# A change to a kernel

A Trainium2 kernel in raw Bass. Each change is traced through the code before it is run; then its result is given, and at the end why.

## The inputs

From the reference program:

~~~python
kernel_name = 'mk_adaln_d1_jaxref_r8_09cd5b'
_drawn_inputs = setup_inputs
def setup_inputs(seed: int=0):
    np.random.seed(seed)
    _w = jnp.asarray
    def _L0_attn_setup():
        import jax, jax.numpy as jnp
        import numpy as np
        D = 128
        key = jax.random.key(seed)
        ks = jax.random.split(key, 7)
        s = 1.0 / np.sqrt(D)
        return {'x': jax.random.normal(ks[0], (4, 256, D), dtype=jnp.float32), 'Wq': jax.random.uniform(ks[1], (D, D), jnp.float32, -s, s), 'bq': jax.random.uniform(ks[2], (D,), jnp.float32, -s, s), 'Wk': jax.random.uniform(ks[3], (D, D), jnp.float32, -s, s), 'bk': jax.random.uniform(ks[4], (D,), jnp.float32, -s, s), 'Wv': jax.random.uniform(ks[5], (D, D), jnp.float32, -s, s), 'bv': jax.random.uniform(ks[6], (D,), jnp.float32, -s, s)}
    _L0_attn_in = _L0_attn_setup()
    def _L0_ffn_setup():
        import jax, jax.numpy as jnp
        import numpy as np
        EMBED_DIM = 128
        HIDDEN_DIM = 512
        NUM_EXPERTS = 8
        TOP_K = 2
        key = jax.random.key(seed)
        ks = jax.random.split(key, 4)
        std1 = float(np.sqrt(2.0 / EMBED_DIM))
        std2 = float(np.sqrt(2.0 / HIDDEN_DIM))
        x = jax.random.normal(ks[0], (1, 256, EMBED_DIM), dtype=jnp.float32)
        w_router = jax.random.normal(ks[1], (EMBED_DIM, NUM_EXPERTS), dtype=jnp.float32) * 0.02
        w1 = jax.random.normal(ks[2], (NUM_EXPERTS, EMBED_DIM, HIDDEN_DIM), dtype=jnp.float32) * std1
        b1 = jnp.zeros((NUM_EXPERTS, HIDDEN_DIM), dtype=jnp.float32)
        w2 = jax.random.normal(ks[3], (NUM_EXPERTS, HIDDEN_DIM, EMBED_DIM), dtype=jnp.float32) * std2
        b2 = jnp.zeros((NUM_EXPERTS, EMBED_DIM), dtype=jnp.float32)
        return {'x': x, 'w_router': w_router, 'w1': w1, 'b1': b1, 'w2': w2, 'b2': b2}
    _L0_ffn_in = _L0_ffn_setup()
    _L0_c = _w((lambda *s: np.random.randn(*s).astype(np.float32) * 0.05)(4, 128))
    _L0_wmod = _w((lambda *s: np.random.randn(*s).astype(np.float32) * 0.05)(128, 6 * 128) * 128 ** (-0.5))
    _d = {'L0_attn_x': _L0_attn_in['x'], 'L0_attn_Wq': _L0_attn_in['Wq'], 'L0_attn_bq': _L0_attn_in['bq'], 'L0_attn_Wk': _L0_attn_in['Wk'], 'L0_attn_bk': _L0_attn_in['bk'], 'L0_attn_Wv': _L0_attn_in['Wv'], 'L0_attn_bv': _L0_attn_in['bv'], 'L0_ffn_w_router': _L0_ffn_in['w_router'], 'L0_ffn_w1': _L0_ffn_in['w1'], 'L0_ffn_b1': _L0_ffn_in['b1'], 'L0_ffn_w2': _L0_ffn_in['w2'], 'L0_ffn_b2': _L0_ffn_in['b2'], 'L0_c': _L0_c, 'L0_wmod': _L0_wmod}
    _x0 = _d['L0_attn_x']
    _d['L0_attn_x'] = jax.random.normal(jax.random.fold_in(jax.random.key(seed), 1), (4, 1024, 128), dtype=_x0.dtype)
    del _x0
    return _d
def setup_inputs(seed=0):
    import zlib
    import numpy as np
    out = dict(_drawn_inputs(seed))
    spreads = {'L0_ffn_b1': (0.0, 0.8), 'L0_ffn_b2': (0.0, 0.8)}
    factors = {'L0_attn_bq': 3.924, 'L0_attn_bk': 8.0, 'L0_attn_bv': 3.66}
    for name, (base, spread) in spreads.items():
        noise = np.random.default_rng([zlib.crc32(name.encode()), seed]).standard_normal(out[name].shape)
        drawn = base * np.exp(spread * noise) if base else spread * noise
        out[name] = jnp.asarray(drawn.astype(out[name].dtype))
    for name, factor in factors.items():
        out[name] = (out[name] * factor).astype(out[name].dtype)
    return out
~~~

## The kernel

This version passes the check below. Parts that the changes do not touch are left out, as marked.

~~~python
from contextlib import ExitStack
import concourse.bass as bass
from concourse import mybir
ALU = mybir.AluOpType
ACT = mybir.ActivationFunctionType
AX = mybir.AxisListType
F32 = mybir.dt.float32
F32R = mybir.dt.float32r
I32 = mybir.dt.int32
U32 = mybir.dt.uint32
P = 128
D = 128
B = 4
SEQ = 1024
TPB = SEQ // P
NT = B * TPB
GQ = 4
NG = NT // GQ
E = 8
HID = 512
HB = HID // P
TOPK = 2
HALVES = 2
HT = NT // HALVES
TILES = (HT * P * TOPK + E * (P - 1)) // P
TILES += TILES % 2
ROW = D + 2
PAIRS = NT * P * TOPK
NSLOT = HALVES * TILES * P
EPS = 1e-5
THR = HT
ROUNDS_A = {2: ("P", 0), 3: ("P", 2), 4: ("P", 3), 5: ("P", 4), 6: ("P", 5), 7: ("P", 7)}
ROUNDS_B = {0: ("G", 2), 1: ("G", 0), 2: ("P", 1), 3: ("G", 1), 4: ("G", 2), 5: ("G", 0), 6: ("P", 6), 7: ("G", 1)}
MODS = {(0, "a"): 0, (0, "b"): 1, (1, "a"): 2, (1, "b"): 3}
TAIL = {NT + 1: (None, ("G", NG - 2, 0)), NT + 2: (None, ("G", NG - 1, 0)),
        NT + 3: (("G", NG - 2, 1), ("G", NG - 2, 2)), NT + 4: (("G", NG - 1, 1), ("G", NG - 1, 2))}
STEPS = NT + 5
ROUTE0 = HT + 8
NBUF = 4
ALL_TILES = HALVES * TILES
CHUNK = 4
NCHUNK = NT // CHUNK
def rounds_of(i, where):
    if i > NT:
        return TAIL[i]["ab".index(where)]
    if where == "a" and i == ROUTE0 + 2:
        return ("R", 0, 0)
    if (i, where) in MODS:
        return ("M", MODS[i, where], 0)
    r = (ROUNDS_A if where == "a" else ROUNDS_B).get(i % TPB)
    if r is None:
        return None
    kind, n = r
    if kind == "P":
        b = i // TPB + 1
        return ("P", b, n) if b < B else None
    last = {0: 9, 1: 11, 2: 12}[n]
    if (i - last) % GQ or i < last:
        return None
    return ("G", (i - last) // GQ, n)
def parts_of(i):
    if i == NT + 1:
        return [(NG - 1, n) for n in range(4)]
    return [((i - 5) // GQ, (i - 5) % GQ)] if 5 <= i <= NT else []
def all_rounds():
    order = [("P", 0, n) for n in range(8)]
    for i in range(STEPS):
        order += [r for r in (rounds_of(i, "a"), rounds_of(i, "b")) if r]
    return order + [("R", 1, 0)]
def schedule():
    order = [("attend", i) for i in range(NT + 3)]
    order += [("tile", -1), ("tile", 0), ("attend", NT + 3), ("tile", 1), ("tile", 2), ("attend", NT + 4)]
    for t in range(3, ALL_TILES + 1):
        order.append(("tile", t))
        if t % 2 and 5 <= t < 5 + 2 * ROUTE_STAGES:
            order.append(("route", (t - 5) // 2))
        n, rest = divmod(t - TILES - 8, 6)
        if rest == 0 and 0 <= n < NCHUNK // HALVES:
            order.append(("chunk", n))
    return order + [("chunk", n) for n in range(NCHUNK // HALVES, NCHUNK)]
ROUTE_STAGES = 7
def build(nc, x, Wq, bq, Wk, bk, Wv, bv, w_router, w1, b1, w2, b2, c, wmod, out):
    NTH = {r: n for n, r in enumerate(all_rounds())}
    ORDER = schedule()
    with ExitStack() as ctx:
        def sb(name, shape, dt=F32):
            return ctx.enter_context(nc.sbuf_tensor(name, shape, dt))
        def sem(name):
            return ctx.enter_context(nc.semaphore(name))
        ps_s = ctx.enter_context(nc.psum_tensor("ps_s", [P, 2, SEQ], F32))
        ps_t = ctx.enter_context(nc.psum_tensor("ps_t", [P, TPB, P], F32))
        ps_o = ctx.enter_context(nc.psum_tensor("ps_o", [P, GQ * P], F32))
        ps_m = ctx.enter_context(nc.psum_tensor("ps_m", [P, GQ * P], F32))
        ident = sb("ident", [P, P])
        before = sb("before", [P, P])
# ... lines 96 to 101 left out
        x_sb = sb("x_sb", [P, NT, D])
# ... lines 103 to 111 left out
        mod_b = sb("mod_b", [P, B, 3, D])
# ... lines 113 to 129 left out
        v_sb = sb("v_sb", [P, 2, TPB, D])
        nmax = sb("nmax", [P, NT])
        rsum = sb("rsum", [P, NT])
        rinv = sb("rinv", [P, NT])
        probs = sb("probs", [P, 2, SEQ])
        pT = sb("pT", [P, 2, TPB, GQ * P])
# ... lines 136 to 140 left out
        h2 = sb("h2", [P, NT, ROW])
# ... lines 142 to 149 left out
        top_w = sb("top_w", [P, NT, 8])
# ... lines 151 to 163 left out
        slot_i = sb("slot_i", [P, HALVES, TOPK, HT], I32)
# ... lines 165 to 177 left out
        yy = pT[:, 1].rearrange("p a b -> p (a b)").rearrange("p (n t kd) -> p n t kd", n=4, t=CHUNK)
# ... lines 179 to 181 left out
        slots_dram = nc.dram_tensor("slots", (NSLOT, ROW), F32, kind="Internal").ap()
        y_dram = nc.dram_tensor("pairs", (PAIRS + NSLOT, D), F32, kind="Internal").ap()
        S = {n: sem(n) for n in (
            "ident_ready w_loaded x_loaded c_loaded wmod_loaded w1_loaded w2_loaded bias_loaded "
            "mod_mm mod_ready c_exp_ready c_silu_ready wT_mm wT_hi_ready wT_lo_ready "
            "var1_ready rstd1_ready var2_ready rstd2_ready z1_ready dve_chain pool_chain act_chain "
            "m_filled m_freed h_hi_ready h_lo_ready qk_hi qk_lo v_ready "
            "scores max_ready exp_ready turned copied pv_part o_scaled h2_ready "
            "h2T_ready logits_ready route_sub route_exp route_hot route_slots route_tiles blank_ready "
            "slots_blank scattered_0 scattered_1 x_in_0 x_in_1 x_in_2 x_in_3 xT_mm xT_ready hid_mm tile_weights gelu_ready "
            "y_mm y_ready dst_ready y_out_0 y_out_1 y_out_2 y_out_3 y_in_0 y_in_1 y_in_2 y_in_3 combined out_done").split()}
        def s(name):
            return S[name]
        x_t = x.rearrange("b (t p) d -> p (b t) d", p=P)
        out_t = out.rearrange("b (t p) d -> p (b t) d", p=P)
        y_pairs = y_dram[0:PAIRS].rearrange("(t p k) d -> p t (k d)", p=P, k=TOPK)
        def ps_h(t):
            return ps_s[:, t % 2, 0:HID]
        def ps_x(t):
            return ps_s[:, t % 2, 512:512 + P]
        def ps_y(t):
            return ps_t[:, t % 2 * 4]
        def bank_of(r):
            kind, who, n = r
            if kind != "P" or who or n == 0:
                return ps_m[:]
            if n <= 4:
                return ps_s[:, (n - 1) // 2, (n - 1) % 2 * 512:(n - 1) % 2 * 512 + 512]
            return {5: ps_t[:, 4:8].rearrange("p a b -> p (a b)"), 6: ps_o[:],
                    7: ps_t[:, 0:4].rearrange("p a b -> p (a b)")}[n]
        def load_expert(eng, t):
            return eng.value_load(tile_i[0:1, t:t + 1], min_val=0, max_val=E - 1)
        block = ctx.enter_context(nc.Block())
        @block.sync
        def _(sp):
            for b in range(B):
                sp.dma_start(x_sb[:, b * TPB:(b + 1) * TPB], x_t[:, b * TPB:(b + 1) * TPB]).then_inc(s("x_loaded"), 16)
                if b == 0:
                    for h, w in enumerate((Wq, Wk, Wv)):
                        sp.dma_start(w_raw[:, h], w).then_inc(s("w_loaded"), 16)
                    sp.dma_start(wmod_sb, wmod.rearrange("k (j f) -> k j f", j=6)).then_inc(s("wmod_loaded"), 16)
                sp.wait_ge(s("x_loaded"), 16 * (b + 1))
            sp.dma_start(w2_sb[:], w2.rearrange("e (j p) d -> p e j d", p=P)).then_inc(s("w2_loaded"), 16)
            sp.wait_ge(s("blank_ready"), 1)
            sp.dma_start(slots_dram.rearrange("(p t) r -> p t r", p=P),
                         blank[:].rearrange("p (o r) -> p o r", o=1).to_broadcast([P, ALL_TILES, ROW])).then_inc(s("slots_blank"), 16)
            sp.dma_start(w1_sb[:], w1.rearrange("e k h -> k e h")).then_inc(s("w1_loaded"), 16)
            sp.dma_start(b2_bc[:], b2.rearrange("(o e) d -> o (e d)", o=1).to_broadcast([P, E * D])).then_inc(s("bias_loaded"), 16)
            sp.dma_start(b1_cols[:], b1.rearrange("e (j p) -> p (e j)", p=P), allow_slow_non_contiguous=True).then_inc(s("bias_loaded"), 16)
            def load_tile(t):
                if t % TILES == 0:
                    sp.wait_ge(s(f"scattered_{t // TILES}"), 16 * TOPK * HT)
                if t >= NBUF:
                    sp.wait_ge(s("xT_mm"), t - NBUF + 1)
                    sp.wait_ge(s("dst_ready"), t - NBUF + 1)
                sp.dma_start(xs[:, t % NBUF], slots_dram[t * P:(t + 1) * P]).then_inc(s(f"x_in_{t % NBUF}"), 16)
            def load_pairs(half):
                n_out = (half + 1) * TILES // NBUF
                for u in range(NBUF):
                    sp.wait_ge(s(f"y_out_{u}"), 16 * n_out)
                for n in range(4):
                    if half:
                        sp.wait_ge(s("combined"), n + 1)
                    else:
                        sp.wait_ge(s("pv_part"), NT)
                    a = half * HT + n * CHUNK
                    sp.dma_start(yy[:, n], y_pairs[:, a:a + CHUNK]).then_inc(s(f"y_in_{n}"), 16)
            def store(n):
                sp.wait_ge(s("combined"), n + 1)
                sp.dma_start(out_t[:, n * CHUNK:(n + 1) * CHUNK], x_sb[:, n * CHUNK:(n + 1) * CHUNK]).then_inc(s("out_done"), 16)
            for t in range(NBUF - 1):
                load_tile(t)
            for what, n in ORDER:
                if what == "tile" and 0 <= n < ALL_TILES - NBUF + 1:
                    load_tile(n + NBUF - 1)
                if what == "tile" and n == TILES + 4:
                    load_pairs(0)
                if what == "tile" and n > TILES + 10 and (n - TILES - 10) % 6 == 0 and (n - TILES - 10) // 6 <= 4:
                    store((n - TILES - 10) // 6 - 1)
            load_pairs(1)
            for n in range(4, NCHUNK):
                store(n)
            sp.wait_ge(s("out_done"), 16 * NCHUNK)
        @block.gpsimd
        def _(pool):
            chain = [0]
            def link(ins):
                chain[0] += 1
                ins.then_inc(s("pool_chain"), 1)
                pool.wait_ge(s("pool_chain"), chain[0])
            nc.gpsimd.memset(ident[:], 0.0).then_inc(s("pool_chain"), 1)
            nc.gpsimd.memset(before[:], 0.0).then_inc(s("pool_chain"), 1)
            nc.gpsimd.memset(ones[:], 1.0).then_inc(s("pool_chain"), 1)
            nc.gpsimd.memset(keep[:], 1.0).then_inc(s("pool_chain"), 1)
            chain[0] = 4
            pool.wait_ge(s("pool_chain"), 4)
            nc.gpsimd.affine_select(out=ident[:], in_=ident[:], compare_op=ALU.not_equal, fill=1.0, base=0,
                                    pattern=[[-1, P]], channel_multiplier=1).then_inc(s("ident_ready"), 1)
# ... lines 280 to 290 left out
            link(nc.gpsimd.memset(mhalf[:], -0.5))
            nc.gpsimd.memset(blank[:, D + 1:D + 2], -1.0).then_inc(s("blank_ready"), 1)
            def power(rstd, var):
                return nc.gpsimd.tensor_tensor(rstd, var, mhalf[:], ALU.pow)
            def rstd1_of(b, n):
                pool.wait_ge(s("var1_ready"), 2 * b + n + 1)
                power(rstd1[:, n * GQ:(n + 1) * GQ], var1[:, n * GQ:(n + 1) * GQ]).then_inc(s("rstd1_ready"), 1)
            def rstd2_of(g):
                pool.wait_ge(s("var2_ready"), g + 1)
                power(rstd2[:], var2[:]).then_inc(s("rstd2_ready"), 1)
            def h_low(b, n):
                k = 2 * b + n
                pool.wait_ge(s("h_hi_ready"), k + 1)
                nc.gpsimd.tensor_tensor(h_lo[:, n * 512:(n + 1) * 512], h_f[:], h_hi[:, n * 512:(n + 1) * 512].bitcast(F32),
                                        ALU.subtract).then_inc(s("h_lo_ready"), 1)
            def scatter(half, a, n):
                if a == 0:
                    pool.wait_ge(s("route_slots"), half + 1)
                    if half == 0:
                        pool.wait_ge(s("slots_blank"), 16)
                for t in range(a, a + n):
                    for k in range(TOPK):
                        nc.gpsimd.indirect_dma_start(
                            out=slots_dram, out_offset=bass.IndirectOffsetOnAxis(ap=slot_i[:, half, k, t:t + 1], axis=0),
                            in_=h2[:, half * HT + t], in_offset=None).then_inc(s(f"scattered_{half}"), 16)
            def attend(i):
                if i % TPB < 2 and i // TPB + 1 < B:
                    rstd1_of(i // TPB + 1, i % TPB)
                for where in "ab":
                    r = rounds_of(i, where)
                    if r and r[0] == "P" and r[2] < 2:
                        h_low(r[1], r[2])
                    if r and r[0] == "G" and r[2] == 0:
                        rstd2_of(r[1])
                if ROUTE0 + 2 <= i < ROUTE0 + 10:
                    scatter(0, 2 * (i - ROUTE0 - 2), 2)
            def send(t):
                u = t % NBUF
                pool.wait_ge(s("y_ready"), t + 1)
                nc.gpsimd.indirect_dma_start(
                    out=y_dram, out_offset=bass.IndirectOffsetOnAxis(ap=dst_i[:, u, 0:1], axis=0),
                    in_=y_sb[:, u], in_offset=None).then_inc(s(f"y_out_{u}"), 16)
            rstd1_of(0, 0)
            rstd1_of(0, 1)
            h_low(0, 0)
            h_low(0, 1)
            route_end = 5 + 2 * (ROUTE_STAGES - 1)
            for what, n in ORDER:
                if what == "attend":
                    attend(n)
                if what == "tile" and n >= 1:
                    send(n - 1)
                    if route_end + 1 <= n < route_end + 1 + HT:
                        scatter(1, n - route_end - 1, 1)
        @block.scalar
        def _(act):
            act.dma_start(cT[:], c.rearrange("b k -> k b"), allow_slow_non_contiguous=True).then_inc(s("c_loaded"), 16)
            act.dma_start(b_cols[:, 0:1], bq.rearrange("(d o) -> d o", o=1)).then_inc(s("c_loaded"), 16)
            act.dma_start(b_cols[:, 1:2], bk.rearrange("(d o) -> d o", o=1)).then_inc(s("c_loaded"), 16)
            act.dma_start(bv_bc[:], bv.rearrange("(o d) -> o d", o=1).to_broadcast([P, D])).then_inc(s("c_loaded"), 16)
            act.dma_start(wr_sb[:], w_router).then_inc(s("c_loaded"), 16)
            act.wait_ge(s("c_loaded"), 80)
            nc.scalar.activation(c_exp[:], cT[:], ACT.Exp, scale=-1.0).then_inc(s("c_exp_ready"), 1)
            act.wait_ge(s("wT_mm"), 1)
            nc.scalar.activation(wT_hi[:].rearrange("p a b -> p (a b)"), ps_o[:, 0:3 * D], ACT.Copy).then_inc(s("wT_hi_ready"), 1)
            def round_of(r):
                kind, who, n = r
                if kind == "P" and n < 2:
                    act.wait_ge(s("m_freed"), NTH[r] + 1)
                    if who >= 1:
                        act.wait_ge(s("m_filled"), NTH[("P", who - 1, 7)] + 1)
                    nc.scalar.activation(h_hi[:, n * 512:(n + 1) * 512], h_f[:], ACT.Copy).then_inc(s("h_hi_ready"), 1)
                if kind == "P" and 2 <= n < 6:
                    act.wait_ge(s("m_filled"), NTH[r] + 1)
                    t_hi = (q_hi, k_hi)[(n - 2) // 2]
                    col = (n % 2) * 512
                    nc.scalar.activation(t_hi[:, who % 2, col:col + 512], bank_of(r), ACT.Identity,
                                         bias=b_cols[:, (n - 2) // 2:(n - 2) // 2 + 1]).then_inc(s("qk_hi"), 1)
                if kind == "G" and n == 1:
                    act.wait_ge(s("m_filled"), NTH[r] + 1)
                    act.wait_ge(s("h_lo_ready"), 2 * min(B, (GQ * who + 9) // TPB + 2))
                    nc.scalar.activation(h2T[:], ps_m[:], ACT.Copy).then_inc(s("m_freed"), 1)
            def scale_output(g):
                act.wait_ge(s("pv_part"), 4 * (g + 1))
                if g >= 1:
                    act.wait_ge(s("m_filled"), NTH[("G", g - 1, 0)] + 1)
                nc.scalar.activation(oT[:], ps_o[:], ACT.Copy,
                                     scale=mod_a[:, 2, g * GQ // TPB:g * GQ // TPB + 1]).then_inc(s("o_scaled"), 1)
            def attend(i):
                if i >= 9 and (i - 9) % GQ == 0:
                    scale_output((i - 9) // GQ)
                if rounds_of(i, "a"):
                    round_of(rounds_of(i, "a"))
                if i < NT:
                    act.wait_ge(s("max_ready"), i + 1)
                    if i >= 2:
                        act.wait_ge(s("turned"), i - 1)
                    nc.scalar.activation(probs[:, i % 2], ps_s[:, i % 2], ACT.Exp, bias=nmax[:, i:i + 1],
                                         accum_out=rsum[:, i:i + 1]).then_inc(s("exp_ready"), 1)
                if 1 <= i <= NT:
                    j = i - 1
                    act.wait_ge(s("turned"), j + 1)
                    if j // GQ >= 2 and j % GQ == 0:
                        act.wait_ge(s("pv_part"), 4 * (j // GQ - 1))
                    q = j % GQ
                    nc.scalar.activation(pT[:, j // GQ % 2, :, q * P:(q + 1) * P], ps_t[:], ACT.Copy).then_inc(s("copied"), 1)
                if i == NT + 1:
                    scale_last()
                if rounds_of(i, "b"):
                    round_of(rounds_of(i, "b"))
                if i == ROUTE0:
                    route_exp(0)
            def scale_last():
                scale_output(NG - 1)
            def route_exp(half):
                act.wait_ge(s("route_sub"), half + 1)
                nc.scalar.activation(r_exp[:], r_sub[:], ACT.Exp).then_inc(s("route_exp"), 1)
            def tile(t):
                if 0 <= t < ALL_TILES:
                    act.wait_ge(s("tile_weights"), t + 1)
                    act.wait_ge(s("hid_mm"), t + 1)
                    if t >= 2:
                        act.wait_ge(s("y_mm"), t - 1)
                    for j in range(HB):
                        ins = nc.scalar.activation(gT[:, t % 2, j * P:(j + 1) * P], ps_h(t)[:, j * P:(j + 1) * P],
                                                   ACT.Gelu_apprx_tanh, bias=b1_t[:, t % 2, j:j + 1])
                    ins.then_inc(s("gelu_ready"), 1)
            for n in range(8):
                round_of(("P", 0, n))
            for what, n in ORDER:
                if what == "attend":
                    attend(n)
                if what == "tile":
                    tile(n)
                if what == "route" and n == 1:
                    route_exp(1)
        @block.vector
        def _(dve):
            chain = [0]
            def link(ins):
                chain[0] += 1
                ins.then_inc(s("dve_chain"), 1)
                dve.wait_ge(s("dve_chain"), chain[0])
# ... lines 434 to 460 left out
            def clamp(g, sgn):
                link(nc.vector.tensor_scalar(sgn, g, 0.0, 2.0, ALU.is_ge, ALU.mult))
                link(nc.vector.scalar_tensor_tensor(g, g, -1.0, g, ALU.mult, ALU.max))
                link(nc.vector.tensor_scalar(g, g, 0.25, None, ALU.max))
                nc.vector.scalar_tensor_tensor(g, sgn, -1.0, g, ALU.add, ALU.mult).then_inc(s("mod_ready"), 1)
# ... lines 466 to 486 left out
            def round_of(r):
                kind, who, n = r
                if kind == "P" and n < 2:
                    dve.wait_ge(s("m_filled"), NTH[r] + 1)
                    if 2 * who + n >= 1:
                        dve.wait_ge(s("h_lo_ready"), 2 * who + n)
                    if who >= 1 and n == 0 and ("G", 2 * who - 5, 2) in NTH:
                        dve.wait_ge(s("m_filled"), NTH[("G", 2 * who - 5, 2)] + 1)
                    nc.vector.tensor_scalar(h_f[:], bank_of(r), mod_a[:, 1, who:who + 1], mod_a[:, 0, who:who + 1],
                                            ALU.mult, ALU.add).then_inc(s("m_freed"), 1)
                if kind == "P" and 2 <= n < 6:
                    dve.wait_ge(s("qk_hi"), 4 * who + n - 1)
                    w = (n - 2) // 2
                    t_hi, t_lo = ((q_hi, q_lo), (k_hi, k_lo))[w]
                    col = (n % 2) * 512
                    nc.vector.scalar_tensor_tensor(t_lo[:, who % 2, col:col + 512], bank_of(r), b_cols[:, w:w + 1],
                                                   t_hi[:, who % 2, col:col + 512].bitcast(F32),
                                                   ALU.add, ALU.subtract).then_inc(s("m_freed"), 1)
                if kind == "P" and n >= 6:
                    dve.wait_ge(s("m_filled"), NTH[r] + 1)
                    a = (n - 6) * GQ
                    nc.vector.tensor_tensor(v_sb[:, who % 2, a:a + GQ], bank_of(r).rearrange("p (a b) -> p a b", a=GQ),
                                            bv_bc[:].rearrange("p (o d) -> p o d", o=1).to_broadcast([P, GQ, D]),
                                            ALU.add).then_inc(s("m_freed"), 1)
                if kind == "R":
                    dve.wait_ge(s("m_filled"), NTH[r] + 1)
                    m = ps_m[:, 0:2 * HT * E].rearrange("p (w t e) -> p w t e", w=2, e=E)
                    nc.vector.tensor_copy(pos[:], m[:, 0])
                    nc.vector.tensor_copy(totals[:], m[:, 1].rearrange("p t e -> p e t")).then_inc(s("m_freed"), 1)
                    dve.wait_ge(s("m_freed"), NTH[r] + 1)
                if kind == "M":
                    dve.wait_ge(s("m_filled"), NTH[r] + 1)
                    m = ps_m[:, 0:3 * D].rearrange("p (j f) -> p j f", j=3)
                    nc.vector.tensor_copy(mod_b[:, who, 0], m[:, 0])
                    nc.vector.tensor_scalar(mod_b[:, who, 1], m[:, 1], 1.0, None, ALU.add)
                    nc.vector.tensor_copy(mod_b[:, who, 2], m[:, 2]).then_inc(s("m_freed"), 1)
                    dve.wait_ge(s("m_freed"), NTH[r] + 1)
                    clamp(mod_b[:, who, 2], sgn_b[:])
                    dve.wait_ge(s("mod_ready"), 2 + who)
                if kind == "G" and n == 0:
                    a = who * GQ
                    link(nc.vector.reciprocal(rinv[:, a:a + GQ], rsum[:, a:a + GQ]))
                    dve.wait_ge(s("m_filled"), NTH[r] + 1)
                    for t in range(a, a + GQ):
                        ins = nc.vector.scalar_tensor_tensor(x_sb[:, t], ps_m[:, (t - a) * P:(t - a + 1) * P], rinv[:, t:t + 1],
                                                             x_sb[:, t], ALU.mult, ALU.add)
                    ins.then_inc(s("m_freed"), 1)
                    dve.wait_ge(s("m_freed"), NTH[r] + 1)
                    for t in range(a, a + GQ):
                        ins = nc.vector.bn_stats(stats[:, t - a], x_sb[:, t])
# ... lines 537 to 541 left out
                    link(ins)
                    nc.vector.tensor_scalar(var2[:], mv2[:, :, 1], EPS, None, ALU.add).then_inc(s("var2_ready"), 1)
                if kind == "G" and n == 2:
                    dve.wait_ge(s("m_filled"), NTH[r] + 1)
# ... lines 546 to 548 left out
            def bc_t(ap):
                return ap.rearrange("p (t o) -> p t o", o=1).to_broadcast([P, HT, E])
# ... lines 551 to 594 left out
                    nc.vector.tensor_copy(slot_i[:, half], slot_f[:]).then_inc(s("route_slots"), 1)
# ... lines 596 to 603 left out
            def attend(i):
                if i < NT:
                    dve.wait_ge(s("scores"), i + 1)
                    nc.vector.tensor_reduce(nmax[:, i:i + 1], ps_s[:, i % 2], AX.X, ALU.max, negate=True).then_inc(s("max_ready"), 1)
                if i % TPB in (1, 2) and i // TPB + 1 < B:
                    ln1_rows(i // TPB + 1, i % TPB - 1)
                if rounds_of(i, "a"):
                    round_of(rounds_of(i, "a"))
                if i % TPB < 2 and i // TPB + 1 < B:
                    ln1_stats(i // TPB + 1, i % TPB)
                before_last = rounds_of(i - 1, "b") if i else None
                if before_last and before_last[0] == "G" and before_last[2] == 0:
                    ln2_rows(before_last[1])
                if rounds_of(i, "b"):
                    round_of(rounds_of(i, "b"))
                if ROUTE0 <= i < ROUTE0 + 3:
                    for stage in ((0, 1), (2,), (3, 4, 5, 6))[i - ROUTE0]:
                        route(0, stage)
            expert = {}
            def tile(t):
                if t == -1:
                    dve.wait_ge(s("bias_loaded"), 32)
                    dve.wait_ge(s("w1_loaded"), 16)
                if t + 1 < ALL_TILES:
                    v, w = (t + 1) % 2, (t + 1) % NBUF
                    dve.wait_ge(s("xT_mm"), t + 2)
                    if t >= 1:
                        dve.wait_ge(s("hid_mm"), t)
                    nc.vector.tensor_copy(xT[:, v], ps_x(t + 1)).then_inc(s("xT_ready"), 1)
                    nc.vector.tensor_scalar(dst_f[:, t + 1:t + 2], xs[:, w, D + 1:D + 2], tile_e[:, t + 1:t + 2],
                                            xs[:, w, D:D + 1], ALU.is_equal, ALU.add).then_inc(s("dst_ready"), 1)
                if t + 1 < ALL_TILES:
                    e = expert[t + 1] = load_expert(dve, t + 1)
                    nc.vector.tensor_copy(w1_t[:, v], w1_sb[:].rearrange("p e h -> p (e h)")[:, bass.ds(e * HID, HID)])
                    if t >= 1:
                        dve.wait_ge(s("gelu_ready"), t)
                    nc.vector.tensor_copy(b1_t[:, v], b1_cols[:, bass.ds(e * HB, HB)]).then_inc(s("tile_weights"), 1)
                if t >= 1:
                    u = (t - 1) % NBUF
                    dve.wait_ge(s("dst_ready"), t)
                    if t - 1 >= NBUF:
                        dve.wait_ge(s(f"y_out_{u}"), 16 * ((t - 1) // NBUF))
                    nc.vector.tensor_tensor(dst_i[:, u], dst_f[:, t - 1:t], trash[:, t - 1:t], ALU.min)
                    dve.wait_ge(s("y_mm"), t)
                    nc.vector.tensor_tensor(y_sb[:, u], ps_y(t - 1), b2_bc[:, bass.ds(expert.pop(t - 1) * D, D)],
                                            ALU.add).then_inc(s("y_ready"), 1)
            def chunk(n):
                a = n * CHUNK
                dve.wait_ge(s(f"y_in_{n % 4}"), 16 * (n // 4 + 1))
                yc = yy[:, n % 4]
                for t in range(CHUNK):
                    ins = nc.vector.tensor_scalar(yc[:, t, 0:D], yc[:, t, 0:D], top_w[:, a + t, 0:1], None, ALU.mult)
                link(ins)
                for t in range(CHUNK):
                    ins = nc.vector.scalar_tensor_tensor(yc[:, t, 0:D], yc[:, t, D:2 * D], top_w[:, a + t, 1:2], yc[:, t, 0:D], ALU.mult, ALU.add)
                link(ins)
                link(nc.vector.tensor_tensor(yc[:, :, 0:D], yc[:, :, 0:D], mod_b[:, a // TPB, 2:3].to_broadcast([P, CHUNK, D]), ALU.mult))
                nc.vector.tensor_tensor(x_sb[:, a:a + CHUNK], x_sb[:, a:a + CHUNK], yc[:, :, 0:D], ALU.add).then_inc(s("combined"), 1)
            for n in range(8):
                round_of(("P", 0, n))
            for what, n in ORDER:
                if what == "attend":
                    attend(n)
                if what == "tile":
                    tile(n)
                if what == "route":
                    if n == 3:
                        round_of(("R", 1, 0))
                    route(1, n)
                if what == "chunk":
                    chunk(n)
        @block.tensor
        def _(pe):
            def product3(o, l_hi, l_lo, r_hi, r_lo, first=True, last=True):
                nc.tensor.matmul(o, l_hi, r_hi, start=first, stop=False)
                nc.tensor.matmul(o, l_hi, r_lo, start=False, stop=False)
                return nc.tensor.matmul(o, l_lo, r_hi, start=False, stop=last)
# ... lines 681 to 690 left out
            def round_of(r):
                kind, who, n = r
                if NTH[r] >= 8:
                    pe.wait_ge(s("m_freed"), NTH[r])
                bank = bank_of(r)
                if kind == "P" and n < 2:
                    pe.wait_ge(s("z1_ready"), 2 * who + n + 1)
                    for t in range(GQ):
                        ins = nc.tensor.transpose(bank[:, t * P:(t + 1) * P], h2[:, who * TPB + n * GQ + t, 0:D], ident[:])
                if kind == "P" and 2 <= n < 6:
                    if n == 2:
                        pe.wait_ge(s("h_lo_ready"), 2 * who + 2)
                        if who == 0:
                            pe.wait_ge(s("wT_lo_ready"), 1)
                            pe.wait_ge(s("mod_ready"), 1)
                    w, col = (n - 2) // 2, (n % 2) * 512
                    ins = product3(bank, wT_hi[:, w], wT_lo[:, w], h_hi[:, col:col + 512], h_lo[:, col:col + 512])
                if kind == "P" and n >= 6:
                    for t in range(GQ):
                        a = ((n - 6) * GQ + t) * P
                        ins = product3(bank[:, t * P:(t + 1) * P], h_hi[:, a:a + P], h_lo[:, a:a + P], wT_hi[:, 2], wT_lo[:, 2])
                if kind == "R":
                    pe.wait_ge(s("route_hot"), who + 1)
                    m = hot2[:].rearrange("p t e -> p (t e)")
                    nc.tensor.matmul(ps_m[:, 0:HT * E], before[:], m, start=True, stop=True)
                    ins = nc.tensor.matmul(ps_m[:, HT * E:2 * HT * E], ones[:], m, start=True, stop=True)
                if kind == "M":
                    ins = nc.tensor.matmul(ps_m[:, 0:3 * D], c_rep[:, who], wmod_sb[:, 3:6].rearrange("p a b -> p (a b)"), start=True, stop=True)
                if kind == "G" and n == 0:
                    pe.wait_ge(s("o_scaled"), who + 1)
                    for t in range(GQ):
                        ins = nc.tensor.transpose(ps_m[:, t * P:(t + 1) * P], oT[:, t * P:(t + 1) * P], ident[:])
                if kind == "G" and n == 1:
                    pe.wait_ge(s("h2_ready"), who + 1)
                    for t in range(GQ):
                        ins = nc.tensor.transpose(ps_m[:, t * P:(t + 1) * P], h2[:, who * GQ + t, 0:D], ident[:])
                if kind == "G" and n == 2:
                    for t in range(GQ):
                        ins = nc.tensor.matmul(ps_m[:, t * E:(t + 1) * E], h2T[:, t * P:(t + 1) * P], wr_sb[:], start=True, stop=True)
                ins.then_inc(s("m_filled"), 1)
            def attend(i):
                if i < NT:
                    b = i // TPB
                    if i >= 2:
                        pe.wait_ge(s("exp_ready"), i - 1)
                    if i % TPB == 0:
                        pe.wait_ge(s("m_freed"), NTH[("P", b, 5 if b else 7)] + 1)
                    q = (i % TPB) * P
                    for half in range(2):
                        ins = product3(ps_s[:, i % 2, half * 512:(half + 1) * 512], q_hi[:, b % 2, q:q + P], q_lo[:, b % 2, q:q + P],
                                       k_hi[:, b % 2, half * 512:(half + 1) * 512], k_lo[:, b % 2, half * 512:(half + 1) * 512])
                    ins.then_inc(s("scores"), 1)
                if rounds_of(i, "a"):
                    round_of(rounds_of(i, "a"))
                for g, part in parts_of(i):
                    if part == 0:
                        pe.wait_ge(s("copied"), GQ * (g + 1))
                        pe.wait_ge(s("m_freed"), NTH[("P", g * GQ // TPB, 7)] + 1)
                        if g >= 1:
                            pe.wait_ge(s("o_scaled"), g)
                    for kb in (2 * part, 2 * part + 1):
                        ins = nc.tensor.matmul(ps_o[:], v_sb[:, g * GQ // TPB % 2, kb], pT[:, g % 2, kb], start=(kb == 0), stop=(kb == TPB - 1))
                    ins.then_inc(s("pv_part"), 1)
                if 1 <= i <= NT:
                    j = i - 1
                    pe.wait_ge(s("exp_ready"), j + 1)
                    if j >= 1:
                        pe.wait_ge(s("copied"), j)
                    for kb in range(TPB):
                        ins = nc.tensor.transpose(ps_t[:, kb], probs[:, j % 2, kb * P:(kb + 1) * P], ident[:])
                    ins.then_inc(s("turned"), 1)
                if rounds_of(i, "b"):
                    round_of(rounds_of(i, "b"))
            expert = {}
            def tile(t):
                if t + 1 < ALL_TILES:
                    v = (t + 1) % NBUF
# ... lines 768 to 811 left out
_INS = ['L0_attn_x', 'L0_attn_Wq', 'L0_attn_bq', 'L0_attn_Wk', 'L0_attn_bk', 'L0_attn_Wv', 'L0_attn_bv',
        'L0_ffn_w_router', 'L0_ffn_w1', 'L0_ffn_b1', 'L0_ffn_w2', 'L0_ffn_b2', 'L0_c', 'L0_wmod']
def kernel(**inputs):
# ... lines 815 to 820 left out
    for name in _INS:
        a = _np.ascontiguousarray(inputs[name])
        arrays[f"in_{name}_dram"] = a
        args.append(nc.dram_tensor(f"in_{name}_dram", a.shape, _mybir.dt.from_np(a.dtype), kind="ExternalInput").ap())
    args.append(nc.dram_tensor("out_dram", (B, SEQ, D), F32, kind="ExternalOutput").ap())
# ... lines 826 to 829 left out
~~~

## The check

Each version is built for the chip and then run in the instruction-level simulator with its race detector on. The run must end, and the outputs must be finite and agree with the reference within bounds. A version can fail by a data race, a semaphore race, a deadlock, NaN or inf, wrong values, a read of memory that it has not written, or a refusal by the build. The simulator fills memory that was never written with NaN and refuses most reads of bytes that still belong to an earlier tile.

## Change 1, to the kernel above

~~~diff
--- before.py
+++ after.py
@@ -29,21 +29,28 @@
 NSLOT = HALVES * TILES * P
 EPS = 1e-5
 THR = HT
-ROUNDS_A = {2: ("P", 0), 3: ("P", 2), 4: ("P", 3), 5: ("P", 4), 6: ("P", 5), 7: ("P", 7)}
-ROUNDS_B = {0: ("G", 2), 1: ("G", 0), 2: ("P", 1), 3: ("G", 1), 4: ("G", 2), 5: ("G", 0), 6: ("P", 6), 7: ("G", 1)}
+ROUNDS_A = {0: ("P", 7), 2: ("G", 2), 3: ("P", 1), 4: ("P", 2), 5: ("P", 4), 6: ("P", 5), 7: ("P", 6)}
+ROUNDS_B = {1: ("G", 1), 2: ("P", 0), 3: ("G", 0), 4: ("P", 3), 5: ("G", 1), 6: ("G", 2), 7: ("G", 0)}
+G_STEP = {0: 7, 1: 9, 2: 10}
 MODS = {(0, "a"): 0, (0, "b"): 1, (1, "a"): 2, (1, "b"): 3}
-TAIL = {NT + 1: (None, ("G", NG - 2, 0)), NT + 2: (None, ("G", NG - 1, 0)),
-        NT + 3: (("G", NG - 2, 1), ("G", NG - 2, 2)), NT + 4: (("G", NG - 1, 1), ("G", NG - 1, 2))}
-STEPS = NT + 5
-ROUTE0 = HT + 8
+TAIL = {NT + 1: (("G", NG - 2, 1), ("G", NG - 1, 0)), NT + 2: (("G", NG - 2, 2), ("G", NG - 1, 1)),
+        NT + 3: (("G", NG - 1, 2), None)}
+STEPS = NT + 4
+ROUTE0 = GQ * (NG // 2 - 1) + G_STEP[2]
 NBUF = 4
 ALL_TILES = HALVES * TILES
 CHUNK = 4
 NCHUNK = NT // CHUNK
+ROUTE_STAGES = 7
+ROUTE1 = 3
+SCATTERS = HT * TOPK
+SCATTER0 = (ROUTE0 + 3, 5)
+SCATTER1 = ROUTE1 + ROUTE_STAGES
+SCATTER1_TILES = TILES - NBUF + 1 - SCATTER1
 def rounds_of(i, where):
     if i > NT:
         return TAIL[i]["ab".index(where)]
-    if where == "a" and i == ROUTE0 + 2:
+    if where == "b" and i == ROUTE0 + 2:
         return ("R", 0, 0)
     if (i, where) in MODS:
         return ("M", MODS[i, where], 0)
@@ -52,33 +59,31 @@
         return None
     kind, n = r
     if kind == "P":
-        b = i // TPB + 1
-        return ("P", b, n) if b < B else None
-    last = {0: 9, 1: 11, 2: 12}[n]
-    if (i - last) % GQ or i < last:
-        return None
-    return ("G", (i - last) // GQ, n)
+        b = i // TPB + (0 if n == 7 else 1)
+        return ("P", b, n) if 1 <= b < B else None
+    first = i - G_STEP[n]
+    return ("G", first // GQ, n) if first >= 0 and first % GQ == 0 else None
 def parts_of(i):
-    if i == NT + 1:
-        return [(NG - 1, n) for n in range(4)]
-    return [((i - 5) // GQ, (i - 5) % GQ)] if 5 <= i <= NT else []
+    if i >= NT - 1:
+        return {NT - 1: [(NG - 1, 0), (NG - 1, 1)], NT: [(NG - 1, 2)], NT + 1: [(NG - 1, 3)]}.get(i, [])
+    g, n = divmod(i - GQ - 1, GQ)
+    return [(g, 2 * n), (g, 2 * n + 1)] if g >= 0 and n < 2 else []
 def all_rounds():
     order = [("P", 0, n) for n in range(8)]
     for i in range(STEPS):
         order += [r for r in (rounds_of(i, "a"), rounds_of(i, "b")) if r]
     return order + [("R", 1, 0)]
 def schedule():
-    order = [("attend", i) for i in range(NT + 3)]
-    order += [("tile", -1), ("tile", 0), ("attend", NT + 3), ("tile", 1), ("tile", 2), ("attend", NT + 4)]
+    order = [("attend", i) for i in range(NT + 2)]
+    order += [("tile", -1), ("tile", 0), ("attend", NT + 2), ("tile", 1), ("tile", 2), ("attend", NT + 3)]
     for t in range(3, ALL_TILES + 1):
         order.append(("tile", t))
-        if t % 2 and 5 <= t < 5 + 2 * ROUTE_STAGES:
-            order.append(("route", (t - 5) // 2))
-        n, rest = divmod(t - TILES - 8, 6)
-        if rest == 0 and 0 <= n < NCHUNK // HALVES:
-            order.append(("chunk", n))
-    return order + [("chunk", n) for n in range(NCHUNK // HALVES, NCHUNK)]
-ROUTE_STAGES = 7
+        if ROUTE1 <= t < ROUTE1 + ROUTE_STAGES:
+            order.append(("route", t - ROUTE1))
+        n, rest = divmod(t - TILES - 8, 2)
+        if rest == 0 and 0 <= n < HT:
+            order.append(("combine", (n, 1)))
+    return order + [("combine", (a, CHUNK)) for a in range(HT, NT, CHUNK)]
 def build(nc, x, Wq, bq, Wk, bk, Wv, bv, w_router, w1, b1, w2, b2, c, wmod, out):
     NTH = {r: n for n, r in enumerate(all_rounds())}
     ORDER = schedule()
@@ -189,7 +194,7 @@
             "scores max_ready exp_ready turned copied pv_part o_scaled h2_ready "
             "h2T_ready logits_ready route_sub route_exp route_hot route_slots route_tiles blank_ready "
             "slots_blank scattered_0 scattered_1 x_in_0 x_in_1 x_in_2 x_in_3 xT_mm xT_ready hid_mm tile_weights gelu_ready "
-            "y_mm y_ready dst_ready y_out_0 y_out_1 y_out_2 y_out_3 y_in_0 y_in_1 y_in_2 y_in_3 combined out_done").split()}
+            "y_mm y_ready dst_ready y_out_0 y_out_1 y_out_2 y_out_3 y_in_0 y_in_1 y_in_2 y_in_3 weighed combined out_done").split()}
         def s(name):
             return S[name]
         x_t = x.rearrange("b (t p) d -> p (b t) d", p=P)
@@ -241,13 +246,13 @@
                     sp.wait_ge(s(f"y_out_{u}"), 16 * n_out)
                 for n in range(4):
                     if half:
-                        sp.wait_ge(s("combined"), n + 1)
+                        sp.wait_ge(s("combined"), CHUNK * (n + 1))
                     else:
                         sp.wait_ge(s("pv_part"), NT)
                     a = half * HT + n * CHUNK
                     sp.dma_start(yy[:, n], y_pairs[:, a:a + CHUNK]).then_inc(s(f"y_in_{n}"), 16)
             def store(n):
-                sp.wait_ge(s("combined"), n + 1)
+                sp.wait_ge(s("combined"), CHUNK * (n + 1) if n < NCHUNK // HALVES else HT + n + 1 - NCHUNK // HALVES)
                 sp.dma_start(out_t[:, n * CHUNK:(n + 1) * CHUNK], x_sb[:, n * CHUNK:(n + 1) * CHUNK]).then_inc(s("out_done"), 16)
             for t in range(NBUF - 1):
                 load_tile(t)
@@ -256,10 +261,10 @@
                     load_tile(n + NBUF - 1)
                 if what == "tile" and n == TILES + 4:
                     load_pairs(0)
-                if what == "tile" and n > TILES + 10 and (n - TILES - 10) % 6 == 0 and (n - TILES - 10) // 6 <= 4:
-                    store((n - TILES - 10) // 6 - 1)
+                if what == "combine" and n[0] < HT and n[0] % CHUNK == CHUNK - 1:
+                    store(n[0] // CHUNK)
             load_pairs(1)
-            for n in range(4, NCHUNK):
+            for n in range(NCHUNK // HALVES, NCHUNK):
                 store(n)
             sp.wait_ge(s("out_done"), 16 * NCHUNK)
         @block.gpsimd
@@ -304,16 +309,18 @@
                 nc.gpsimd.tensor_tensor(h_lo[:, n * 512:(n + 1) * 512], h_f[:], h_hi[:, n * 512:(n + 1) * 512].bitcast(F32),
                                         ALU.subtract).then_inc(s("h_lo_ready"), 1)
             def scatter(half, a, n):
-                if a == 0:
-                    pool.wait_ge(s("route_slots"), half + 1)
-                    if half == 0:
-                        pool.wait_ge(s("slots_blank"), 16)
-                for t in range(a, a + n):
-                    for k in range(TOPK):
-                        nc.gpsimd.indirect_dma_start(
-                            out=slots_dram, out_offset=bass.IndirectOffsetOnAxis(ap=slot_i[:, half, k, t:t + 1], axis=0),
-                            in_=h2[:, half * HT + t], in_offset=None).then_inc(s(f"scattered_{half}"), 16)
+                for m in range(a, min(a + n, SCATTERS)):
+                    if m == 0:
+                        pool.wait_ge(s("route_slots"), half + 1)
+                        if half == 0:
+                            pool.wait_ge(s("slots_blank"), 16)
+                    t, k = divmod(m, TOPK)
+                    nc.gpsimd.indirect_dma_start(
+                        out=slots_dram, out_offset=bass.IndirectOffsetOnAxis(ap=slot_i[:, half, k, t:t + 1], axis=0),
+                        in_=h2[:, half * HT + t], in_offset=None).then_inc(s(f"scattered_{half}"), 16)
             def attend(i):
+                if i >= SCATTER0[0]:
+                    scatter(0, SCATTER0[1] * (i - SCATTER0[0]), SCATTER0[1])
                 if i % TPB < 2 and i // TPB + 1 < B:
                     rstd1_of(i // TPB + 1, i % TPB)
                 for where in "ab":
@@ -322,8 +329,6 @@
                         h_low(r[1], r[2])
                     if r and r[0] == "G" and r[2] == 0:
                         rstd2_of(r[1])
-                if ROUTE0 + 2 <= i < ROUTE0 + 10:
-                    scatter(0, 2 * (i - ROUTE0 - 2), 2)
             def send(t):
                 u = t % NBUF
                 pool.wait_ge(s("y_ready"), t + 1)
@@ -334,14 +339,14 @@
             rstd1_of(0, 1)
             h_low(0, 0)
             h_low(0, 1)
-            route_end = 5 + 2 * (ROUTE_STAGES - 1)
             for what, n in ORDER:
                 if what == "attend":
                     attend(n)
                 if what == "tile" and n >= 1:
                     send(n - 1)
-                    if route_end + 1 <= n < route_end + 1 + HT:
-                        scatter(1, n - route_end - 1, 1)
+                    if SCATTER1 <= n < SCATTER1 + SCATTER1_TILES:
+                        a, z = ((n - SCATTER1 + m) * SCATTERS // SCATTER1_TILES for m in (0, 1))
+                        scatter(1, a, z - a)
         @block.scalar
         def _(act):
             act.dma_start(cT[:], c.rearrange("b k -> k b"), allow_slow_non_contiguous=True).then_inc(s("c_loaded"), 16)
@@ -368,7 +373,7 @@
                                          bias=b_cols[:, (n - 2) // 2:(n - 2) // 2 + 1]).then_inc(s("qk_hi"), 1)
                 if kind == "G" and n == 1:
                     act.wait_ge(s("m_filled"), NTH[r] + 1)
-                    act.wait_ge(s("h_lo_ready"), 2 * min(B, (GQ * who + 9) // TPB + 2))
+                    act.wait_ge(s("h_lo_ready"), 2 * min(B, (who + 1) // 2 + 2))
                     nc.scalar.activation(h2T[:], ps_m[:], ACT.Copy).then_inc(s("m_freed"), 1)
             def scale_output(g):
                 act.wait_ge(s("pv_part"), 4 * (g + 1))
@@ -377,8 +382,8 @@
                 nc.scalar.activation(oT[:], ps_o[:], ACT.Copy,
                                      scale=mod_a[:, 2, g * GQ // TPB:g * GQ // TPB + 1]).then_inc(s("o_scaled"), 1)
             def attend(i):
-                if i >= 9 and (i - 9) % GQ == 0:
-                    scale_output((i - 9) // GQ)
+                if i >= G_STEP[0] and (i - G_STEP[0]) % GQ == 0 and i < NT:
+                    scale_output((i - G_STEP[0]) // GQ)
                 if rounds_of(i, "a"):
                     round_of(rounds_of(i, "a"))
                 if i < NT:
@@ -415,6 +420,15 @@
                         ins = nc.scalar.activation(gT[:, t % 2, j * P:(j + 1) * P], ps_h(t)[:, j * P:(j + 1) * P],
                                                    ACT.Gelu_apprx_tanh, bias=b1_t[:, t % 2, j:j + 1])
                     ins.then_inc(s("gelu_ready"), 1)
+            def weigh(a, n):
+                c = a // CHUNK
+                if a % CHUNK == 0:
+                    act.wait_ge(s(f"y_in_{c % 4}"), 16 * (c // 4 + 1))
+                for t in range(a, a + n):
+                    for k in range(TOPK):
+                        y = yy[:, c % 4, t % CHUNK, k * D:(k + 1) * D]
+                        ins = nc.scalar.activation(y, y, ACT.Copy, scale=top_w[:, t, k:k + 1])
+                ins.then_inc(s("weighed"), 1)
             for n in range(8):
                 round_of(("P", 0, n))
             for what, n in ORDER:
@@ -424,6 +438,8 @@
                     tile(n)
                 if what == "route" and n == 1:
                     route_exp(1)
+                if what == "combine":
+                    weigh(*n)
         @block.vector
         def _(dve):
             chain = [0]
@@ -490,8 +506,8 @@
                     dve.wait_ge(s("m_filled"), NTH[r] + 1)
                     if 2 * who + n >= 1:
                         dve.wait_ge(s("h_lo_ready"), 2 * who + n)
-                    if who >= 1 and n == 0 and ("G", 2 * who - 5, 2) in NTH:
-                        dve.wait_ge(s("m_filled"), NTH[("G", 2 * who - 5, 2)] + 1)
+                    if n == 0 and who >= 2:
+                        dve.wait_ge(s("m_filled"), NTH[("G", 2 * who - 4, 2)] + 1)
                     nc.vector.tensor_scalar(h_f[:], bank_of(r), mod_a[:, 1, who:who + 1], mod_a[:, 0, who:who + 1],
                                             ALU.mult, ALU.add).then_inc(s("m_freed"), 1)
                 if kind == "P" and 2 <= n < 6:
@@ -647,18 +663,14 @@
                     dve.wait_ge(s("y_mm"), t)
                     nc.vector.tensor_tensor(y_sb[:, u], ps_y(t - 1), b2_bc[:, bass.ds(expert.pop(t - 1) * D, D)],
                                             ALU.add).then_inc(s("y_ready"), 1)
-            def chunk(n):
-                a = n * CHUNK
-                dve.wait_ge(s(f"y_in_{n % 4}"), 16 * (n // 4 + 1))
-                yc = yy[:, n % 4]
-                for t in range(CHUNK):
-                    ins = nc.vector.tensor_scalar(yc[:, t, 0:D], yc[:, t, 0:D], top_w[:, a + t, 0:1], None, ALU.mult)
-                link(ins)
-                for t in range(CHUNK):
-                    ins = nc.vector.scalar_tensor_tensor(yc[:, t, 0:D], yc[:, t, D:2 * D], top_w[:, a + t, 1:2], yc[:, t, 0:D], ALU.mult, ALU.add)
-                link(ins)
-                link(nc.vector.tensor_tensor(yc[:, :, 0:D], yc[:, :, 0:D], mod_b[:, a // TPB, 2:3].to_broadcast([P, CHUNK, D]), ALU.mult))
-                nc.vector.tensor_tensor(x_sb[:, a:a + CHUNK], x_sb[:, a:a + CHUNK], yc[:, :, 0:D], ALU.add).then_inc(s("combined"), 1)
+            combines = [0]
+            def combine(a, n):
+                combines[0] += 1
+                dve.wait_ge(s("weighed"), combines[0])
+                yc = yy[:, a // CHUNK % 4, a % CHUNK:a % CHUNK + n]
+                link(nc.vector.tensor_tensor(yc[:, :, 0:D], yc[:, :, 0:D], yc[:, :, D:2 * D], ALU.add))
+                link(nc.vector.tensor_tensor(yc[:, :, 0:D], yc[:, :, 0:D], mod_b[:, a // TPB, 2:3].to_broadcast([P, n, D]), ALU.mult))
+                nc.vector.tensor_tensor(x_sb[:, a:a + n], x_sb[:, a:a + n], yc[:, :, 0:D], ALU.add).then_inc(s("combined"), 1)
             for n in range(8):
                 round_of(("P", 0, n))
             for what, n in ORDER:
@@ -670,8 +682,8 @@
                     if n == 3:
                         round_of(("R", 1, 0))
                     route(1, n)
-                if what == "chunk":
-                    chunk(n)
+                if what == "combine":
+                    combine(*n)
         @block.tensor
         def _(pe):
             def product3(o, l_hi, l_lo, r_hi, r_lo, first=True, last=True):
@@ -744,12 +756,20 @@
                     round_of(rounds_of(i, "a"))
                 for g, part in parts_of(i):
                     if part == 0:
-                        pe.wait_ge(s("copied"), GQ * (g + 1))
                         pe.wait_ge(s("m_freed"), NTH[("P", g * GQ // TPB, 7)] + 1)
                         if g >= 1:
                             pe.wait_ge(s("o_scaled"), g)
-                    for kb in (2 * part, 2 * part + 1):
-                        ins = nc.tensor.matmul(ps_o[:], v_sb[:, g * GQ // TPB % 2, kb], pT[:, g % 2, kb], start=(kb == 0), stop=(kb == TPB - 1))
+                    v = v_sb[:, g * GQ // TPB % 2]
+                    if g < NG - 1:
+                        if part == 0:
+                            pe.wait_ge(s("copied"), GQ * (g + 1))
+                        for kb in (2 * part, 2 * part + 1):
+                            ins = nc.tensor.matmul(ps_o[:], v[:, kb], pT[:, g % 2, kb], start=(kb == 0), stop=(kb == TPB - 1))
+                    else:
+                        pe.wait_ge(s("copied"), GQ * g + part + 1)
+                        q = slice(part * P, (part + 1) * P)
+                        for kb in range(TPB):
+                            ins = nc.tensor.matmul(ps_o[:, q], v[:, kb], pT[:, g % 2, kb, q], start=(kb == 0), stop=(kb == TPB - 1))
                     ins.then_inc(s("pv_part"), 1)
                 if 1 <= i <= NT:
                     j = i - 1
~~~

### Trace

1. Hunks in order.
- Constants: round tables, `G_STEP`, `TAIL`, `STEPS`=36, `ROUTE0`=4*3+10=22, `ROUTE1`=3, the scatter constants. TILES=40, ALL_TILES=80, NT=32, HT=16, NG=8.
- `rounds_of`, `parts_of`, `schedule`: order of ps_m rounds, PV parts on ps_o, tiles, route stages; `chunk` becomes `combine`.
- New semaphore `weighed`.
- SP: the `combined` counts in `load_pairs` and `store`; place of the stores.
- Pool: `scatter` counted per DMA; 5 per attend for half 0, spread over 27 tiles for half 1.
- ACT: `h_lo_ready` count, `scale_output` step, new `weigh` on yy and top_w.
- DVE: `m_filled` wait before h_f; `combine` replaces `chunk`.
- PE: the last group's PV goes in query columns of ps_o.

2. Rounds by hand. G(g,0), G(g,1), G(g,2) fall at i=7+4g, 9+4g, 10+4g. Steps i=7 "b", 9 "b", 10 "a" give g=0; i=27, 29, 30 give g=5. G(6,0) is 31 "b"; TAIL gives G(6,1) at 33 "a", G(7,0) at 33 "b", G(6,2) at 34 "a", G(7,1) at 34 "b", G(7,2) at 35 "a". Batch 1: P0 at 2 "b", P1 at 3 "a", P2/P3 at 4, P4 at 5, P5 at 6, P6 at 7, P7 at 8 "a". Each round occurs once, and `schedule` runs attends 0 to 35.

3. Does h2T overwrite live h_f data, if they alias? Lines are left out, but the waits suggest it. G(g,1) waits for `h_lo_ready` 4, 6, 6, 8 for g=0..3 at i=9, 13, 17, 21; P0 of batch 2 is at 10 "b" and of batch 3 at 18 "b", so these counts name every earlier h_low. In reverse, `NTH[("G", 2 * who - 4, 2)] + 1` names G(0,2) at 10 "a" and G(2,2) at 18 "a", each just before P0. It closes.

4. V and score operands. P7 of batch b is at i=8b, and PV of group 2b starts at 8b+5 with `m_freed` at NTH[P,b,7]+1. h_hi is rewritten at 8b+2, behind ACT's `m_filled` wait on P7. Scores at 8b need P5, done at 8b-2. v_sb of batch b+2 is written from 8b+15, after the last reader at 8b+10. It closes.

5. PV parts. Group g runs parts 0,1 at 5+4g and 2,3 at 6+4g; `copied` 4(g+1) comes from ACT attend 4g+4. Group 7 runs parts 0,1 at 31, 2 at 32, 3 at 33, waiting for `copied` 29, 30, 31, 32. Part 0 also waits for `o_scaled` 7, which ACT gives at the start of attend 31 after `pv_part` 28. No cycle. Each part completes its 8 matmuls over its own 128 columns before the next starts, so by the Trainium skill's PSUM page the next start flag clears bits but not the finished data. `pv_part` still ends at 32.

6. Who orders rsum before G(g,0)? The DVE line `link(nc.vector.reciprocal(rinv[:, a:a + GQ], rsum[:, a:a + GQ]))` stands before that round's `m_filled` wait. The writer is ACT's Exp with `accum_out=rsum[:, i:i + 1]`, which increments `exp_ready`. No direct wait exists, so an earlier DVE wait must carry the order. Middle trip g=3, i=19: DVE waited for `scores` 20, and PE issued score 19 after `exp_ready` 18, while columns 12..15 need 16. That group closes.

7. Last trip, g=7, i=33, columns 28..31, needing `exp_ready` 32. No `scores` wait exists at i=32 or 33. The last one, `scores` 32 at i=31, carries only `exp_ready` 30. DVE then runs G(6,0) at 31 "b", waiting for its `m_filled`. PE's attend(31) before that round has the transposes of j=30 with `pe.wait_ge(s("exp_ready"), j + 1)`, that is 31, PV waits for `copied` 30, and `o_scaled` 7, from ACT before Exp 31. So the order reaches Exp 30, but not Exp 31.

8. Does anything later on DVE cover Exp 31? At i=32 there are no rounds, only ln2_rows(6), whose body is left out; its visible supplier, `rstd2_of(6)`, waits for DVE's `var2_ready`. At i=33 "a" the round is G(6,1), for which DVE's `round_of` has no branch. Then G(7,0) begins with the reciprocal. The next `m_filled` value comes from PE attend(33), after PE's `exp_ready` 32 in attend(32), and DVE waits for it only after the reciprocal. `rsum[:, 31:32]` is thus written by ACT and read by DVE with no order in the printed lines.

9. Is this new? Before, G(6,0) was at 33 "b", after PE's parts with `copied` 32; DVE waited for that `m_filled` in attend(33), then took the G(7,0) reciprocal in attend(34). That carried Exp 31. The move of G(6,0) to i=31 removed the cover. The Trainium skill's overview says engines are independent and ordered only by semaphores, so the usual speed of Exp does not close this.

10. Route and scatter. R(0) at 24 "b" precedes route stages 3 to 6 on DVE in attend(24). Half-0 scatters start at 25, 5 each, the last two at 31; later ranges are empty. Half 1: n=10 gives [0,1), n=36 gives [30,32), 32 in all, before `load_tile(40)` at n=37 waits for 512. Route(1) runs at tiles 3..9. PE's place for R(1) is left out.

11. Combine. Tiles 48..78 give 16 single combines, then four of 4 tiles. ACT waits for `y_in` 16 or 32 and scales in place with [P,1] operands; Copy with an SBUF scale is already used for oT. top_w comes from DVE route stages long before tile 48, carried by `tile_weights`. DVE waits for `weighed` 1..20. SP's reload of slot n waits for `combined` 4(n+1), and the stores wait for 4, 8, 12, 16, then 17..20. Counts agree.

12. Weighing: no cycle or bad count was found. The one open access is the DVE read of rsum column 31 against ACT's last Exp, unordered whatever the timing. An `exp_ready` wait inside the unseen ln2_rows is the only thing that could cover it, and that function has no visible need for one. If Exp 31 is late the values would be wrong too, but the detector should report the missing order first. The forecast is a data race on rsum.

Verdict before the run: it fails with a data race (chance of passing: 8 in 100).

### Result

The version failed with a data race.

~~~text
RaceCondition: Single-core race (core 0)
READ(rsum) without proper synchronization with prior op WRITE(rsum) which is Activation instruction #107, but this READ is only synchronized with Activation instructions through #106.
Prior Instruction I-1198 : ACT Activation wait:S[turned]>=30 out=[dt.float32@probs_set+1024:[[2048, 128], [1, 1024]], dt.float32@rsum_set+31:[[32, 128], [1, 1]]] in=[dt.float32@ps_s_set+1024:[[2048, 128], [1, 1024]], dt.float32@nmax_set+31:[[32, 128], [1, 1]], 1, 0] func=ActivationFunctionType.Exp  update:S[exp_ready]++1
Current Instruction I-2500 : DVE Reciprocal out=[dt.float32@rinv_set+28:[[32, 128], [1, 4]]] in=[dt.float32@rsum_set+28:[[32, 128], [1, 4]]]  update:S[dve_chain]++1
~~~

## Trying a fix

Steps 7 and 8 found it: I-1198 is Exp 31, ACT's write of rsum column 31; I-2500 is DVE's reciprocal over columns 28 to 31, ordered only through Activation #106. A direct `exp_ready` wait for `a + GQ` supplies 32 there and covers every group.

~~~diff
--- before.py
+++ after.py
@@ -542,4 +542,5 @@
                 if kind == "G" and n == 0:
                     a = who * GQ
+                    dve.wait_ge(s("exp_ready"), a + GQ)
                     link(nc.vector.reciprocal(rinv[:, a:a + GQ], rsum[:, a:a + GQ]))
                     dve.wait_ge(s("m_filled"), NTH[r] + 1)
~~~

The wait counts 4(g+1) and tops out at 32, the number of Exps. ACT supplies each count in attend 4g+3, before DVE's round at 7+4g, and none of those Exps needs that round, so no cycle appears. Only ACT raises `exp_ready`, in order, so the count is unambiguous. The remaining risk is a second fault hidden behind this one, likely in left-out aliases around the last attends, the tile start or the combines. Chance of passing: 80 in 100.

The patched version passed the check.

The run confirms that the patched version passes, with change 1 kept whole; it was not run on a chip. The patch cures the fault, since the last reciprocal now waits until Exp 31 has written its sum. The try's "DVE's round at 7+4g" does not hold for g=7: `TAIL` puts G(7,0) at i=33, not 35, which is still after ACT's attend 31. For the earlier groups the order already existed, and nothing of the change is given up. Moving the reciprocal below its round's `m_filled` wait would also serve, because PE waits for `exp_ready` 32 before that round.

## Why change 1 failed

The deciding rule is that a read must be synchronized with the prior write. The Trainium skill's overview adds that engines run independently and that unsynced access is a real hazard, so a chip could read a stale sum if that `Exp` were late.

Before the change placement protected this reciprocal: G(6,0) ran at i=33, after PE had waited for `copied` 32, and DVE waited for its `m_filled` first.

The trace in hindsight. Step 7 decided it, with step 8 showing that nothing printed closes the gap.

Step 12 is false in "the only thing that could cover it": a wait in the lines left out after `bn_stats` in G(6,0) would serve too, and so would a wait for `turned` or `copied` at 32, because PE waits for `exp_ready` 32 before those transposes.

Step 8 rested on the unseen `ln2_rows`; the result settles that doubt, since no order came from it. Step 3 guessed that `h2T` and `h_f` share memory. Step 10 left PE's place for R(1) open. The patched version's pass shows that neither fails this check.

To carry over. When rounds move to other steps of a software pipeline, recount for the last group which semaphore value reaches each operand that has no wait of its own, because the steady-state waits on later tiles stop there.
